# A change to a kernel

A Trainium2 kernel in raw Bass. Each change is traced through the code before it is run; then its result is given, and at the end why.

## The inputs

From the reference program:

~~~python
kernel_name = 'mk_xattn_ffn_d1_seqx_r4_92d52c'
~~~

The reference program's inputs, by name, type and shape:

~~~text
x: float32 [16, 256, 512]
ctx_2048: float32 [16, 256, 512]
L0_ffn_W1: float32 [2048, 512]
L0_ffn_W2: float32 [512, 2048]
~~~

## The kernel

This version passes the check below. Parts that the changes do not touch are left out, as marked.

~~~python
import concourse.bass as bass
from concourse import mybir
from contextlib import ExitStack
from struct import pack, unpack
B, S, D = 16, 256, 512
HEADS = 8
DH = S // HEADS
F = 2048
P = 128
TILES = B * S // P
TH = P // DH
NC = D // P
UNITS = NC * TH
FC = F // D
FG = F // P
RING = 4
MXB = 3
STB = 2
STACK = 16 * 3
EPS = 1e-5
EARLY = 2
MINUS_ONES = unpack("f", pack("HH", 0xBC00, 0xBC00))[0]
OFFSET = 1536.0
MAGIC = 1.5 * 2.0 ** 23 + 0x6600
LEVELS = 127.0
SCALE = DH ** -0.5
Q_UP = 2.0
K_UP = 2.0 ** 13
PLAN = dict(
# ... lines 30 to 32 left out
    aggregate=[-44],
    rstd=[-44],
    xn=[-42],
    key_scale=[-45],
    kh=[-38],
    qh=[-30],
    kl=[-36],
    ql=[-33],
    maxima=[-22, -22, -21, -20, -20, -18, -18, -14, -13, -12, -12, -11, -10, -9, -8, -7],
    ct=[-7],
    ct_evac=[-7],
    ct_low=[-5],
    values=[17, 19, 19, 19],
    sums=[4, 8, 9, 9, 10, 11, 11, 12],
    fold=[13],
    denominators=[19],
    invert=[17],
    attend=[20],
    residual=[19],
    norm2=[22],
    norm2b=[23],
    rstd2=[20],
    xn2=[20],
    absmax2=[25],
    scale2=[25],
    quantise=[25],
    xqt=[27],
    xqt_evac=[26],
# ... lines 61 to 64 left out
    hidden_scale=[34],
    hidden_quantise=[33, 33],
    ht=[36, 39],
    ht_evac=[36, 39],
    second=[38, 41, 41, 42],
    finish=[45],
    max_read=[-22, -21, -21, -20, -20, -18, -18, -13, -12, -11, -10, -10, -9, -8, -8, -8],
    key_scale_b=[-5],
# ... lines 73 to 82 left out
    key_rsqrt=[-48],
    load=[-41],
    load_v=[20],
    stack_qh=[-19],
    stack_kh=[-22],
    stack_ql=[-14],
    stack_kl=[-20],
    xr=[6],
    crow=[4],
    store=[56],
)
SHIFT = {}
WEIGHTS = dict(
    load=[-36, -32, -30, -27, -2, 3, 7, 18],
    rows=[-44, -32, -16, -7],
    abs=[-32, -30, -24, -18, -8, -3, 8, 11],
    sum=[-23, 12],
    sum_pe=[-23, 12],
    quantise=[-25, -20, -15, -7, 12, 15, 21, 23],
    convert=[-13, -9, -6, 4, 18, 21, 22, 24],
)
ORDER = {'pool': ['fold', 'hidden_quantise', 'quantise', 'sums', 'xn', 'residual', 'rstd', 'ql', 'finish', 'rstd2', 'xn2',
          'key_rsqrt'],
 'act': ['qh', 'quantise_act', 'tanh', 'kh', 'ht_evac', 'key_squares', 'ct_evac', 'rescale', 'xqt_evac'],
 'dve': ['absmax2', 'gate', 'aggregate', 'hidden_scale_b', 'norm2b', 'hidden_scale', 'scale2_b', 'scale2',
          'invert_b', 'ct_low', 'hidden_scale_d', 'invert_c', 'hidden_max', 'stats_x', 'max_read',
          'invert', 'norm2', 'hidden_scale_c', 'attend', 'key_scale_b', 'key_scale', 'kl', 'moments',
          'moments2'],
 'pe': ['maxima', 'ht', 'values', 'first', 'second', 'ct', 'key_norm', 'denominators', 'xqt'],
 'sp': ['stack_kh', 'xr', 'crow', 'load', 'load_v', 'store', 'stack_ql', 'stack_kl', 'stack_qh']}
def position(step, n, tile):
    return UNITS * tile + PLAN[step][n] + SHIFT.get(step, {}).get(tile, NONE)[n]
NONE = [0] * UNITS
DUE = {}
for _step in PLAN:
    for _tile in reversed(range(TILES)):
        for _n in range(len(PLAN[_step])):
            DUE.setdefault((_step, position(_step, _n, _tile)), []).append((_tile, (_n,) if len(PLAN[_step]) > 1 else ()))
def due(slot, u, step):
    return [(tile - slot.b, n) for tile, n in DUE.get((step, UNITS * slot.b + u), ())]
class Slot:
    def __init__(self, b):
        self.b = b
    def has(self, off):
        return 0 <= self.b + off < TILES
    def at(self, per_tile, off, more):
        return per_tile * (self.b + off) + more
    def lap(self, off, each):
        return each * ((self.b + off) // RING + 1)
    def half(self, off):
        return 16 * ((self.b + off) // 2 + 1)
    def ring(self, off):
        return (self.b + off) % RING
def wait(engine, sem, slot, per_tile, off, more):
    value = slot.at(per_tile, off, more)
    if value > 0:
        engine.wait_ge(sem, value)
def build(nc, x, ctx_in, values_t, w1t_in, w2t_in, out):
    f32 = mybir.dt.float32
    f16 = mybir.dt.float16
    ALU = mybir.AluOpType
    ACT = mybir.ActivationFunctionType
    AX = mybir.AxisListType
    x_t = x.rearrange("b (t p) d -> (b t) p d", p=P)
    xi_t = x.rearrange("b (t h j) d -> (b t) j h d", h=TH, j=DH)
    ci_t = ctx_in.rearrange("b (t h j) d -> (b t) j h d", h=TH, j=DH)
    o_t = out.rearrange("b (t p) d -> (b t) p d", p=P)
    stack = ExitStack()
    with stack:
        def sb(name, shape, dt):
            return stack.enter_context(nc.sbuf_tensor(name, shape, dt))
        def pb(name, shape, dt):
            return stack.enter_context(nc.psum_tensor(name, shape, dt))
        def sem(name):
            return stack.enter_context(nc.semaphore(name))
        xs = sb("xs", [P, RING, D], f32)
        xr = sb("xr", [P, 2, D], f32)
        cs = sb("cs", [P, RING, D], f32)
        xn = sb("xn", [P, 2, D], f32)
        qh = sb("qh", [P, 2, D], f16)
        ql = sb("ql", [P, 2, D], f16)
        kh = sb("kh", [P, 2, D], f16)
        kl = sb("kl", [P, 2, D], f16)
        ks = sb("ks", [P, RING, TH, D], f16)
        qs = sb("qs", [P, RING, TH, D], f16)
        squares = sb("squares", [P, D], f16)
        vt = sb("vt", [P, 2, NC, P], f32)
        probs = sb("probs", [P, NC, TH, D], f32)
        sums = sb("sums", [P, 3, TH, D], f32)
        dspread = sb("dspread", [P, D // DH, DH], f32)
        rspread = sb("rspread", [P, D // DH], f32)
        rden = sb("rden", [P, D], f32)
        att = sb("att", [P, 2, D], f32)
        xn2 = sb("xn2", [P, D], f32)
        xqt = sb("xqt", [P, NC, P], f16)
        late = sb("late", [P, 16 * D], f32)
        x1 = late[:, 0:RING * D].rearrange("p (r d) -> p r d", d=D)
        hu = late[:, RING * D:RING * D + F]
        xqm = late[:, 8 * D:10 * D].rearrange("p (r d) -> p r d", d=D)
        th = late[:, 10 * D:12 * D].rearrange("p (r d) -> p r d", d=D)
        ys = late[:, 12 * D:14 * D].rearrange("p (r d) -> p r d", d=D)
        hqt = late[:, 14 * D:16 * D].bitcast(f16).rearrange("p (g t) -> p g t", t=P)
        wraw = late[:, :]
        w1t = sb("w1t", [P, NC, F], f16)
        w2t = sb("w2t", [P, FG, D], f16)
        mx = sb("mx", [P, RING, P], f32)
        crow = sb("crow", [UNITS, 2, 2, P], f16)
        bn1 = sb("bn1", [P, RING, 6], f32)
        mv1 = sb("mv1", [P, RING, 2], f32)
# ... lines 192 to 198 left out
        half = sb("half", [P, 1], f32)
        ones = sb("ones", [P, P], f32)
        idf = sb("idf", [P, P], f32)
        idh = sb("idh", [P, P], f16)
        NEGMU, VEPS, RSTD, KSUM, _, KCLAMP, INVK, ESC = range(8)
        AM, AMC, SQ, HZ = range(3, 7)
        HMAX, HS, HR, QS, FO = range(5)
        def low_half(ap):
            return ap.bitcast(f16).rearrange("p (c two) -> p c two", two=2)[:, :, 0]
# ... lines 208 to 210 left out
        bank_a = pb("bank_a", [P, D], f32)
        bank_b = pb("bank_b", [P, D], f32)
        x_loaded = [sem(f"x_loaded{r}") for r in range(RING)]
        c_loaded = [sem(f"c_loaded{r}") for r in range(RING)]
# ... lines 215 to 255 left out
        kh_done = sem("kh_done")
        qh_done = sem("qh_done")
        mx_done = sem("mx_done")
        max_done = sem("max_done")
        ct_done = sem("ct_done")
        ct_evac = sem("ct_evac")
        ct_low = sem("ct_low")
        vt_loaded = [sem(f"vt_loaded{r}") for r in range(2)]
        st_done = sem("st_done")
        exp_done = sem("exp_done")
        pv_done = sem("pv_done")
        sum_done = sem("sum_done")
        sum_folded = sem("sum_folded")
        dn_done = sem("dn_done")
        xqt_done = sem("xqt_done")
        xqt_evac = sem("xqt_evac")
        f1_done = sem("f1_done")
        tanh_done = sem("tanh_done")
        gate_done = sem("gate_done")
        hq_done = sem("hq_done")
        hqa_done = sem("hqa_done")
        ht_done = sem("ht_done")
        ht_evac = sem("ht_evac")
        f2_done = sem("f2_done")
        y_scaled = sem("y_scaled")
        y_done = sem("y_done")
        w_loaded = [[sem(f"w_loaded{k}{q}") for q in range(NC)] for k in range(2)]
        w_abs = sem("w_abs")
        w_step = sem("w_step")
        WS = 4
        w_quant = [sem(f"w_quant{k}") for k in range(2)]
        w_sum = sem("w_sum")
        w_conv = sem("w_conv")
        block = stack.enter_context(nc.Block())
        @block.sync
        def _(sp):
            def fetch(slot, off):
                r = slot.ring(off)
                t = slot.at(1, off, 0)
                wait(sp, kl_done, slot, 1, off - RING, 1)
                sp.dma_start(cs[:, r, :], ci_t[t, :, :, :]).then_inc(c_loaded[r], 16)
                wait(sp, xn_done, slot, 1, off - RING, 1)
                sp.dma_start(xs[:, r, :], xi_t[t, :, :, :]).then_inc(x_loaded[r], 16)
            def load(slot, off):
                if slot.b + off >= EARLY:
                    fetch(slot, off)
            def load_values(slot, off):
                k = slot.ring(off) % 2
                wait(sp, pv_done, slot, NC, off - 2, NC)
                sp.dma_start(vt[:, k, :, :], values_t[slot.at(1, off, 0), :, :, :]).then_inc(vt_loaded[k], 16)
            def stack_rows(slot, off, part, done, dst, groups, stacked):
                r, k = slot.ring(off), slot.ring(off) % 2
                wait(sp, st_done, slot, UNITS, off - RING, UNITS)
                wait(sp, done, slot, 1, off, 1)
                for g in groups:
                    sp.dma_start(dst[DH * g:DH * (g + 1), r, :, :], part[:, k, :]).then_inc(stacked[r], 16)
            def stack_qh(slot, off):
                stack_rows(slot, off, qh, qh_done, qs, (0, 1), q_stacked)
            def stack_kh(slot, off):
                stack_rows(slot, off, kh, kh_done, ks, (0, 2), k_stacked)
            def stack_ql(slot, off):
                stack_rows(slot, off, ql, ql_done, qs, (2,), q_stacked)
            def stack_kl(slot, off):
                stack_rows(slot, off, kl, kl_done, ks, (1,), k_stacked)
            def residual_rows(slot, off):
                k = slot.ring(off) % 2
                wait(sp, x1_done, slot, 1, off - 2, 1)
                sp.dma_start(xr[:, k, :], x_t[slot.at(1, off, 0), :, :]).then_inc(xr_loaded[k], 16)
            def maxima_rows(slot, off):
                r, k = slot.ring(off), slot.ring(off) % 2
                wait(sp, ct_low, slot, 1, off, 1)
                for a in range(2):
                    sp.dma_start(qs[3 * DH + a:3 * DH + a + 1, r, :, :].rearrange("o h m -> o (h m)"), crow[:, k, a, :]).then_inc(c_stacked[r], 16)
            def store(slot, off):
                k = slot.ring(off) % 2
                wait(sp, y_done, slot, 1, off, 1)
                sp.dma_start(o_t[slot.at(1, off, 0), :, :], ys[:, k, :]).then_inc(y_stored[k], 16)
            def weights_load(k, q):
                part = slice(q * F, (q + 1) * F)
                if k == 1:
                    sp.wait_ge(w_conv, q + 1)
                sp.dma_start(wraw[:, part], (w1t_in, w2t_in)[k][:, part]).then_inc(w_loaded[k][q], 16)
            weights = [(WEIGHTS["load"][NC * k + q], weights_load, k, q) for k in range(2) for q in range(NC)]
            def run(slot):
                steps = {"load": load, "load_v": load_values, "stack_qh": stack_qh, "stack_kh": stack_kh, "stack_ql": stack_ql,
                         "stack_kl": stack_kl, "xr": residual_rows, "crow": maxima_rows, "store": store}
                for u in range(UNITS):
                    for name in ORDER["sp"]:
                        for off, number in due(slot, u, name):
                            steps[name](slot, off, *number)
                    for at, step, *which in weights:
                        if at == UNITS * slot.b + u:
                            step(*which)
            for r in range(2):
                sp.sem_inc(y_stored[r], 16)
            for t in range(EARLY):
                fetch(Slot(t), 0)
            for b in range(-6, TILES + 8):
                run(Slot(b))
            for r in range(2):
                sp.wait_ge(y_stored[r], 16 * (TILES // 2 + 1))
        def users(*steps):
            order = sorted((position(step, n, t), ORDER["pe"].index(step), -t, n, step, done, per_tile * t + m)
                           for step, n, done, per_tile, m in steps for t in range(TILES))
            return {(step, n, -t): (before[5], before[6]) for before, (_, _, t, n, step, _, _) in zip(order, order[1:])}
        BANK_A = users(("key_norm", 0, key_clamped, 1, 1), ("ht", 0, ht_evac, 2, 1), ("ht", 1, ht_evac, 2, 2),
                       ("ct", 0, ct_low, 1, 1), ("xqt", 0, xqt_evac, 1, 1),
                       ("first", 1, gate_done, FC, 2), ("first", 3, gate_done, FC, 4))
        BANK_B = users(("denominators", 0, dn_spread, 1, 1), ("first", 0, gate_done, FC, 1), ("first", 2, gate_done, FC, 3),
                       ("second", 0, y_scaled, 1, 1))
        def bank_free(engine, users, slot, off, step, n=0):
            if (step, n, slot.b + off) in users:
                engine.wait_ge(*users[step, n, slot.b + off])
        @block.gpsimd
        def _(pool):
            pool.memset(idf[:, :], 0.0).then_inc(consts0, 1)
            pool.memset(idh[:, :], 0.0).then_inc(consts0, 1)
            pool.memset(ones[:, :], 1.0).then_inc(consts, 1)
            pool.memset(half[:, :], -0.5).then_inc(consts, 1)
            pool.memset(mx[:, :, :], 0.0).then_inc(consts, 1)
# ... lines 376 to 379 left out
            pool.wait_ge(consts, 5)
            def rstd(slot, off):
                sm = sm1[:, slot.ring(off), :]
                wait(pool, x_moments, slot, 2, off, 2)
                pool.tensor_tensor(sm[:, RSTD:RSTD + 1], sm[:, VEPS:VEPS + 1], half[:, :], ALU.pow).then_inc(x_rstd, 1)
            def key_rsqrt(slot, off):
                sm = sm1[:, slot.ring(off), :]
                wait(pool, key_clamped, slot, 1, off, 1)
                pool.tensor_tensor(sm[:, INVK:INVK + 1], sm[:, KCLAMP:KCLAMP + 1], half[:, :], ALU.pow).then_inc(k_rsqrt, 1)
            def normalise(slot, off):
                r, k = slot.ring(off), slot.ring(off) % 2
                sm = sm1[:, r, :]
                wait(pool, x_rstd, slot, 1, off, 1)
                wait(pool, qh_done, slot, 1, off - 2, 1)
                pool.tensor_scalar(xn[:, k, :], xs[:, r, :], sm[:, NEGMU:NEGMU + 1], sm[:, RSTD:RSTD + 1],
                                   ALU.add, ALU.mult).then_inc(xn_done, 1)
            def query_low(slot, off):
                k = slot.ring(off) % 2
                wait(pool, qh_done, slot, 1, off, 1)
                if slot.has(off - 2):
                    pool.wait_ge(q_stacked[slot.ring(off - 2)], slot.lap(off - 2, STACK))
                pool.tensor_tensor(ql[:, k, :], xn[:, k, :], qh[:, k, :], ALU.subtract).then_inc(ql_done, 1)
            def pair_sum(slot, off, n):
                pair, h = divmod(n, TH)
                if h == 0:
                    if pair == 0:
                        wait(pool, dn_done, slot, 1, off - 2, 1)
                    else:
                        wait(pool, sum_folded, slot, 16, off - 1, 16)
                wait(pool, exp_done, slot, UNITS, off, TH * (2 * pair + 1) + h + 1)
                pool.tensor_tensor(sums[:, (slot.ring(off) % 2, 2)[pair], h, :], probs[:, 2 * pair, h, :], probs[:, 2 * pair + 1, h, :],
                                   ALU.add).then_inc(sum_done, 1)
            def fold(slot, off):
                wait(pool, sum_done, slot, 2 * TH, off, 2 * TH)
                pool.dma_start(sums[:, slot.ring(off) % 2, :, :], sums[:, 2, :, :], accum_op=ALU.add).then_inc(sum_folded, 16)
            def residual(slot, off):
                r = slot.ring(off)
                wait(pool, attended, slot, 1, off, 1)
                if slot.b + off == 0:
                    pool.wait_ge(w_conv, NC + 1)
                pool.wait_ge(xr_loaded[r % 2], slot.half(off))
                pool.tensor_tensor(x1[:, r, :], att[:, r % 2, :], xr[:, r % 2, :], ALU.add).then_inc(x1_done, 1)
            def rstd2(slot, off):
                sm = sm2[:, slot.ring(off), :]
                wait(pool, x1_moments, slot, 2, off, 2)
                pool.tensor_tensor(sm[:, RSTD:RSTD + 1], sm[:, VEPS:VEPS + 1], half[:, :], ALU.pow).then_inc(x1_rstd, 1)
            def normalise2(slot, off):
                r = slot.ring(off)
                sm = sm2[:, r, :]
                wait(pool, x1_rstd, slot, 1, off, 1)
                pool.tensor_scalar(xn2[:, :], x1[:, r, :], sm[:, NEGMU:NEGMU + 1], sm[:, RSTD:RSTD + 1],
                                   ALU.add, ALU.mult).then_inc(xn2_done, 1)
            def quantise(slot, off):
                r = slot.ring(off)
                if slot.b + off == 0:
                    pool.wait_ge(w_conv, NC + 3)
                wait(pool, token_scale, slot, 1, off, 1)
                pool.tensor_scalar(xqm[:, r % 2, :], xn2[:, :], sm2[:, r, SQ:SQ + 1], MAGIC, ALU.mult, ALU.add).then_inc(xqm_done, 1)
            def hidden_quantise(slot, off, n):
                if n == 0:
                    wait(pool, hidden_factor, slot, 1, off, 1)
                part = hu[:, 2 * n * D:(2 * n + 1) * D]
                pool.tensor_scalar(part, part, sm3[:, slot.ring(off), QS:QS + 1], MAGIC,
                                   ALU.mult, ALU.add).then_inc(hq_done, 1)
            def finish(slot, off):
                r, k = slot.ring(off), slot.ring(off) % 2
                wait(pool, y_scaled, slot, 1, off, 1)
                pool.tensor_tensor(ys[:, k, :], ys[:, k, :], x1[:, r, :], ALU.add).then_inc(y_done, 1)
            def weights_round(q):
                part = wraw[:, q * F:(q + 1) * F]
                pool.wait_ge(w_step, WS)
                pool.tensor_scalar(part, part, wst[:, 0, 7:8], MAGIC, ALU.mult, ALU.add).then_inc(w_quant[0], 1)
                pool.wait_ge(w_quant[0], 2 * q + 1)
                pool.tensor_scalar(part, part, MAGIC + 1.0, MAGIC - 1.0, ALU.min, ALU.max).then_inc(w_quant[0], 1)
            weights = [(WEIGHTS["quantise"][q], weights_round, q) for q in range(NC)]
            def run(slot):
                steps = {"residual": residual, "rstd2": rstd2, "xn2": normalise2, "quantise": quantise,
                         "hidden_quantise": hidden_quantise, "rstd": rstd,
                         "key_rsqrt": key_rsqrt, "xn": normalise, "ql": query_low, "finish": finish,
                         "sums": pair_sum, "fold": fold}
                for u in range(UNITS):
                    for name in ORDER["pool"]:
                        for off, number in due(slot, u, name):
                            steps[name](slot, off, *number)
                    for at, step, *which in weights:
                        if at == UNITS * slot.b + u:
                            step(*which)
            for b in range(-6, TILES + 8):
                run(Slot(b))
        @block.scalar
        def _(act):
            def exp(slot, u):
                c, h = divmod(u, TH)
                r = slot.ring(0)
                if u == 0:
                    wait(act, k_exponent, slot, 1, 0, 1)
                if h == 0:
                    wait(act, pv_done, slot, NC, -1, c + 1)
                wait(act, sum_done, slot, 2 * TH, -1, TH * (c // 2) + h + 1)
                wait(act, st_done, slot, UNITS, 0, u + 1)
                act.activation(probs[:, c, h, :], st[slot.at(UNITS, 0, u) % STB][:, :], ACT.Exp, scale=sm1[:, r, ESC:ESC + 1]).then_inc(exp_done, 1)
            def key_squares(slot, off):
                r = slot.ring(off)
                act.wait_ge(c_loaded[r], slot.lap(off, 16))
                wait(act, sq_done, slot, 1, off, 0)
                act.activation(squares[:, :], cs[:, r, :], ACT.Square, accum_out=sm1[:, r, KSUM:KSUM + 1]).then_inc(sq_done, 1)
            def key_high(slot, off):
                r, k = slot.ring(off), slot.ring(off) % 2
                if slot.has(off - 2):
                    act.wait_ge(k_stacked[slot.ring(off - 2)], slot.lap(off - 2, STACK))
                wait(act, k_rsqrt, slot, 1, off, 1)
                act.activation(kh[:, k, :], cs[:, r, :], ACT.Copy, scale=sm1[:, r, INVK:INVK + 1]).then_inc(kh_done, 1)
            def query_high(slot, off):
                k = slot.ring(off) % 2
                if slot.has(off - 2):
                    act.wait_ge(q_stacked[slot.ring(off - 2)], slot.lap(off - 2, STACK))
                wait(act, xn_done, slot, 1, off, 1)
                act.copy(qh[:, k, :], xn[:, k, :]).then_inc(qh_done, 1)
            def hidden_evac(slot, off, g):
                if slot.b + off == 0 and g == 0:
                    act.wait_ge(w_conv, 2 * NC)
                wait(act, ht_done, slot, 2, off, g + 1)
                act.activation(hqt[:, FG // 2 * g:FG // 2 * (g + 1), :], bank_a[:, :].bitcast(f16).rearrange("p (c t) -> p c t", t=P),
                               ACT.Copy, bias=-OFFSET).then_inc(ht_evac, 1)
            def hidden_quantise_act(slot, off, n):
                part = hu[:, (2 * n + 1) * D:(2 * n + 2) * D]
                wait(act, hidden_factor, slot, 1, off, 1)
                act.activation(part, part, ACT.Copy, bias=MAGIC, scale=sm3[:, slot.ring(off), QS:QS + 1]).then_inc(hqa_done, 1)
            def maxima_evac(slot, off):
                wait(act, ct_done, slot, 1, off, 1)
                if slot.has(off - 2):
                    act.wait_ge(c_stacked[slot.ring(off - 2)], slot.lap(off - 2, 32))
                act.copy(crow[:, slot.ring(off) % 2, 0, :], bank_a[0:UNITS, 0:P]).then_inc(ct_evac, 1)
            def tokens_evac(slot, off):
                wait(act, xqt_done, slot, 1, off, 1)
                act.activation(xqt[:, :, :], bank_a[:, 0:D // 2].bitcast(f16).rearrange("p (c t) -> p c t", t=P),
                               ACT.Copy, bias=-OFFSET).then_inc(xqt_evac, 1)
            def tanh(slot, off, fc):
                bank = (bank_b, bank_a)[fc % 2]
                wait(act, f1_done, slot, FC, off, fc + 1)
                wait(act, gate_done, slot, FC, off, fc - 1)
                if fc == 0:
                    wait(act, token_step, slot, 1, off, 1)
                act.activation(th[:, fc % 2, :], bank[:, :], ACT.Tanh,
                               scale=sm2[:, slot.ring(off), HZ:HZ + 1]).then_inc(tanh_done, 1)
            def rescale(slot, off):
                r, k = slot.ring(off), slot.ring(off) % 2
                wait(act, f2_done, slot, FC, off, FC)
                wait(act, out_factor, slot, 1, off, 1)
                act.wait_ge(y_stored[k], slot.half(off))
                act.activation(ys[:, k, :], bank_b[:, :], ACT.Copy, scale=sm3[:, r, FO:FO + 1]).then_inc(y_scaled, 1)
            def weights_abs(k, q):
                act.wait_ge(w_loaded[k][q], 16)
                if q + k:
                    act.wait_ge(w_abs, NC * k + q)
                act.activation(w2t[:, 0:NC, :], wraw[:, q * F:(q + 1) * F].rearrange("p (c d) -> p c d", d=D), ACT.Abs,
                               accum_out=wst[:, k, q:q + 1]).then_inc(w_abs, 1)
            def weights_convert(k, q):
                act.wait_ge(w_quant[k], 2 * q + 2)
                dst = w1t[:, q:q + 1, :].rearrange("p c f -> p (c f)") if k == 0 else w2t[:, NC * q:NC * (q + 1), :].rearrange("p g d -> p (g d)")
                act.activation(dst, low_half(wraw[:, q * F:(q + 1) * F]), ACT.Copy, bias=-OFFSET).then_inc(w_conv, 1)
            weights = ([(WEIGHTS["abs"][NC * k + q], weights_abs, k, q) for k in range(2) for q in range(NC)] +
                       [(WEIGHTS["convert"][NC * k + q], weights_convert, k, q) for k in range(2) for q in range(NC)])
            def run(slot):
                steps = {"ct_evac": maxima_evac, "key_squares": key_squares,
                         "kh": key_high, "qh": query_high, "ht_evac": hidden_evac,
                         "xqt_evac": tokens_evac, "tanh": tanh, "rescale": rescale,
                         "quantise_act": hidden_quantise_act}
                for u in range(UNITS):
                    if slot.has(0):
                        exp(slot, u)
                    for name in ORDER["act"]:
                        for off, number in due(slot, u, name):
                            steps[name](slot, off, *number)
                    for at, step, *which in weights:
                        if at == UNITS * slot.b + u:
                            step(*which)
            for b in range(-6, TILES + 8):
                run(Slot(b))
        @block.vector
        def _(dve):
            def stats_x(slot, off):
                r = slot.ring(off)
                dve.wait_ge(x_loaded[r], slot.lap(off, 16))
                dve.bn_stats(bn1[:, r, :], xs[:, r, :]).then_inc(x_stats, 1)
            def aggregate(slot, off):
                r = slot.ring(off)
                sm = sm1[:, r, :]
                wait(dve, x_stats, slot, 1, off, 1)
                dve.bn_aggr(mv1[:, r, :], bn1[:, r, :]).then_inc(x_aggregated, 1)
            def moments(slot, off):
                r = slot.ring(off)
                sm = sm1[:, r, :]
                wait(dve, x_aggregated, slot, 1, off, 1)
                dve.tensor_scalar(sm[:, NEGMU:NEGMU + 1], mv1[:, r, 0:1], -1.0, None, ALU.mult).then_inc(x_moments, 1)
                dve.tensor_scalar(sm[:, VEPS:VEPS + 1], mv1[:, r, 1:2], EPS, Q_UP ** -2, ALU.add, ALU.mult).then_inc(x_moments, 1)
            def key_scale(slot, off):
                sm = sm1[:, slot.ring(off), :]
                wait(dve, norm_done, slot, 1, off, 1)
                dve.tensor_scalar(sm[:, KCLAMP:KCLAMP + 1], bank_a[:, 0:1], 1e-30, K_UP ** -2, ALU.max, ALU.mult).then_inc(key_clamped, 1)
            def key_scale_b(slot, off):
                sm = sm1[:, slot.ring(off), :]
                wait(dve, key_clamped, slot, 1, off, 1)
                wait(dve, k_rsqrt, slot, 1, off, 1)
                dve.tensor_scalar(sm[:, ESC:ESC + 1], sm[:, KCLAMP:KCLAMP + 1], sm[:, INVK:INVK + 1], SCALE / Q_UP,
                                  ALU.mult, ALU.mult).then_inc(k_exponent, 1)
            def key_low(slot, off):
                r, k = slot.ring(off), slot.ring(off) % 2
                wait(dve, kh_done, slot, 1, off, 1)
                dve.scalar_tensor_tensor(out=kl[:, k, :], in0=cs[:, r, :], scalar=sm1[:, r, INVK:INVK + 1],
                                         in1=kh[:, k, :], op0=ALU.mult, op1=ALU.subtract).then_inc(kl_done, 1)
            def maximum(slot, off, m):
                c, h = divmod(m, TH)
                wait(dve, mx_done, slot, UNITS, off, m + 1)
                dve.reduce_max(mx[:, slot.ring(off), NC * h + c:NC * h + c + 1], mxp[slot.at(UNITS, off, m) % MXB][:, :], axis=AX.X).then_inc(max_done, 1)
            def maximum_low(slot, off):
                k = slot.ring(off) % 2
                wait(dve, ct_evac, slot, 1, off, 1)
                dve.tensor_tensor(crow[:, k, 1, :], bank_a[0:UNITS, 0:P], crow[:, k, 0, :], ALU.subtract).then_inc(ct_low, 1)
            def invert(slot, off):
                wait(dve, dn_done, slot, 1, off, 1)
                dve.transpose(dspread[:, :, :].rearrange("p a b -> p (a b)"), bank_b[:, :]).then_inc(dn_spread, 1)
            def invert_b(slot, off):
                wait(dve, dn_spread, slot, 1, off, 1)
                dve.reciprocal(rspread[:, :], dspread[:, :, 0]).then_inc(dn_inverted, 1)
            def invert_c(slot, off):
                wait(dve, dn_inverted, slot, 1, off, 1)
                dve.transpose(rden[:, :], rspread[:, :].unsqueeze(2).to_broadcast([P, D // DH, DH])).then_inc(rden_done, 1)
            def attend(slot, off):
                k = slot.ring(off) % 2
                wait(dve, pv_done, slot, NC, off, NC)
                wait(dve, rden_done, slot, 1, off, 1)
                dve.tensor_tensor(att[:, k, :], pv[:, :], rden[:, :], ALU.mult).then_inc(attended, 1)
            def norm2(slot, off):
                r = slot.ring(off)
                wait(dve, x1_done, slot, 1, off, 1)
                dve.bn_stats(bn2[:, r, :], x1[:, r, :]).then_inc(x1_stats, 1)
            def norm2b(slot, off):
                r = slot.ring(off)
                sm = sm2[:, r, :]
                wait(dve, x1_stats, slot, 1, off, 1)
                dve.bn_aggr(mv2[:, r, :], bn2[:, r, :]).then_inc(x1_aggregated, 1)
            def moments2(slot, off):
                r = slot.ring(off)
                sm = sm2[:, r, :]
                wait(dve, x1_aggregated, slot, 1, off, 1)
                dve.tensor_scalar(sm[:, NEGMU:NEGMU + 1], mv2[:, r, 0:1], -1.0, None, ALU.mult).then_inc(x1_moments, 1)
                dve.tensor_scalar(sm[:, VEPS:VEPS + 1], mv2[:, r, 1:2], EPS, None, ALU.add).then_inc(x1_moments, 1)
            def absmax2(slot, off):
                sm = sm2[:, slot.ring(off), :]
                wait(dve, xn2_done, slot, 1, off, 1)
                dve.tensor_reduce(out=sm[:, AM:AM + 1], in_=xn2[:, :], axis=AX.X, op=ALU.max,
                                  apply_absolute_value=True).then_inc(token_max, 1)
            def scale2(slot, off):
                sm = sm2[:, slot.ring(off), :]
                wait(dve, token_max, slot, 1, off, 1)
                dve.tensor_scalar(sm[:, AMC:AMC + 1], sm[:, AM:AM + 1], 1e-5, 1.0 / LEVELS, ALU.max, ALU.mult).then_inc(token_clamped, 1)
            def scale2_b(slot, off):
                sm = sm2[:, slot.ring(off), :]
                wait(dve, token_clamped, slot, 1, off, 1)
                dve.reciprocal(sm[:, SQ:SQ + 1], sm[:, AMC:AMC + 1]).then_inc(token_scale, 1)
                dve.tensor_scalar(sm[:, HZ:HZ + 1], sm[:, AMC:AMC + 1], wst[:, 0, 8:9], None, ALU.mult).then_inc(token_step, 1)
            def gate(slot, off, fc):
                bank = (bank_b, bank_a)[fc % 2]
                w = slice(fc * D, (fc + 1) * D)
                if fc == 0:
                    wait(dve, ht_done, slot, 2, off - 1, 2)
                wait(dve, tanh_done, slot, FC, off, fc + 1)
                dve.scalar_tensor_tensor(out=hu[:, w], in0=th[:, fc % 2, :], scalar=1.0, in1=bank[:, :],
                                         op0=ALU.add, op1=ALU.mult).then_inc(gate_done, 1)
            def hidden_max(slot, off, fc):
                wait(dve, gate_done, slot, FC, off, fc + 1)
                dve.tensor_reduce(out=hmx[:, slot.ring(off), fc:fc + 1], in_=hu[:, fc * D:(fc + 1) * D], axis=AX.X, op=ALU.max,
                                  apply_absolute_value=True).then_inc(hidden_parts, 1)
            def hidden_scale(slot, off):
                r = slot.ring(off)
                sm = sm3[:, r, :]
                wait(dve, hidden_parts, slot, 4, off, 4)
                dve.tensor_reduce(out=sm[:, HMAX:HMAX + 1], in_=hmx[:, r, :], axis=AX.X, op=ALU.max).then_inc(hidden_peak, 1)
            def hidden_scale_b(slot, off):
                r = slot.ring(off)
                sm = sm3[:, r, :]
                hz = sm2[:, r, HZ:HZ + 1]
                wait(dve, hidden_peak, slot, 1, off, 1)
                dve.tensor_scalar(sm[:, HS:HS + 1], sm[:, HMAX:HMAX + 1], hz, 1e-5, ALU.mult, ALU.max).then_inc(hidden_clamped, 1)
            def hidden_scale_c(slot, off):
                sm = sm3[:, slot.ring(off), :]
                wait(dve, hidden_clamped, slot, 1, off, 1)
                dve.reciprocal(sm[:, HR:HR + 1], sm[:, HS:HS + 1]).then_inc(hidden_inverted, 1)
            def hidden_scale_d(slot, off):
                r = slot.ring(off)
                sm = sm3[:, r, :]
                hz = sm2[:, r, HZ:HZ + 1]
                wait(dve, hidden_inverted, slot, 1, off, 1)
                dve.tensor_scalar(sm[:, QS:QS + 1], sm[:, HR:HR + 1], LEVELS, hz, ALU.mult, ALU.mult).then_inc(hidden_factor, 1)
                dve.tensor_scalar(sm[:, FO:FO + 1], sm[:, HS:HS + 1], wst[:, 1, 8:9], None, ALU.mult).then_inc(out_factor, 1)
            def weights_scale(k):
                w = wst[:, k, :]
                dve.wait_ge(w_abs, NC * (k + 1))
                dve.tensor_reduce(out=w[:, 4:5], in_=w[:, 0:4], axis=AX.X, op=ALU.add).then_inc(w_step, 1)
                dve.wait_ge(w_sum, k + 1)
                dve.tensor_scalar(w[:, 6:7], pv[:, 0:1], 1.0 / (F * D), 1e-5, ALU.mult, ALU.max).then_inc(w_step, 1)
                dve.wait_ge(w_step, WS * k + 2)
                dve.reciprocal(w[:, 7:8], w[:, 6:7]).then_inc(w_step, 1)
                dve.tensor_scalar(w[:, 8:9], w[:, 6:7], (0.5, 1.0 / LEVELS)[k], None, ALU.mult).then_inc(w_step, 1)
            def weights_clamp(q):
                part = wraw[:, q * F:(q + 1) * F]
                dve.wait_ge(w_step, 2 * WS)
                dve.tensor_scalar(part, part, wst[:, 1, 7:8], 1.0, ALU.mult, ALU.min).then_inc(w_quant[1], 1)
                dve.wait_ge(w_quant[1], 2 * q + 1)
                dve.tensor_scalar(part, part, -1.0, MAGIC, ALU.max, ALU.add).then_inc(w_quant[1], 1)
            def weights_rows(k):
                rows = ks[3 * DH:P, k, :, :].rearrange("p h m -> p (h m)").bitcast(f32)
                dve.memset(rows, MINUS_ONES).then_inc(minus_ones, 1)
# ... lines 694 to 696 left out
            def run(slot):
                steps = {"max_read": maximum, "ct_low": maximum_low,
                         "hidden_scale": hidden_scale, "hidden_scale_b": hidden_scale_b,
                         "hidden_scale_c": hidden_scale_c, "hidden_scale_d": hidden_scale_d, "norm2b": norm2b,
                         "moments2": moments2, "absmax2": absmax2, "scale2": scale2, "scale2_b": scale2_b,
                         "gate": gate, "invert": invert, "invert_b": invert_b, "invert_c": invert_c,
                         "attend": attend, "norm2": norm2, "hidden_max": hidden_max, "key_scale": key_scale,
                         "key_scale_b": key_scale_b, "kl": key_low, "stats_x": stats_x, "aggregate": aggregate,
                         "moments": moments}
                for u in range(UNITS):
                    for name in ORDER["dve"]:
                        for off, number in due(slot, u, name):
                            steps[name](slot, off, *number)
                    for at, step, *which in weights:
                        if at == UNITS * slot.b + u:
                            step(*which)
            for b in range(-6, TILES + 8):
                run(Slot(b))
        @block.tensor
        def _(pe):
            pe.wait_ge(consts, 5)
            def scores(slot, u):
                c, h = divmod(u, TH)
                r = slot.ring(0)
                if u == 0:
                    if slot.b < RING:
                        pe.wait_ge(minus_ones, slot.b + 1)
                    pe.wait_ge(c_stacked[r], slot.lap(0, 32))
                wait(pe, exp_done, slot, UNITS, 0, u + 1 - STB)
                pe.matmul(st[slot.at(UNITS, 0, u) % STB][:, :], ks[0:3 * DH + 2, r, h, c * P:(c + 1) * P], qs[0:3 * DH + 2, r, h, :],
                          start=True, stop=True).then_inc(st_done, 1)
            def maxima(slot, off, m):
                c, h = divmod(m, TH)
                r = slot.ring(off)
                if m == 0:
                    pe.wait_ge(k_stacked[r], slot.lap(off, STACK))
                    pe.wait_ge(q_stacked[r], slot.lap(off, STACK))
                wait(pe, max_done, slot, UNITS, off, m + 1 - MXB)
                pe.matmul(mxp[slot.at(UNITS, off, m) % MXB][:, :], qs[0:3 * DH, r, h, c * P:(c + 1) * P], ks[0:3 * DH, r, h, :],
                          start=True, stop=True).then_inc(mx_done, 1)
            def values(slot, off, c):
                k = slot.ring(off) % 2
                wait(pe, exp_done, slot, UNITS, off, TH * (c + 1))
                if c == 0:
                    if slot.b + off == 0:
                        pe.wait_ge(w_step, 2 * WS)
                    pe.wait_ge(vt_loaded[k], slot.half(off))
                    wait(pe, attended, slot, 1, off - 1, 1)
                for h in range(TH):
                    last = pe.matmul(pv[DH * h:DH * (h + 1), :], vt[:, k, c, DH * h:DH * (h + 1)], probs[:, c, h, :],
                                     start=(c == 0), stop=(c == NC - 1), skip_group_check=True)
                last.then_inc(pv_done, 1)
            def denominators(slot, off):
                wait(pe, sum_folded, slot, 16, off, 16)
                bank_free(pe, BANK_B, slot, off, "denominators")
                for h in range(TH):
                    last = pe.matmul(bank_b[DH * h:DH * (h + 1), :], ones[:, 0:DH], sums[:, slot.ring(off) % 2, h, :],
                                     start=True, stop=True, skip_group_check=True)
                last.then_inc(dn_done, 1)
            def hidden_transpose(slot, off, g):
                wait(pe, hq_done, slot, 2, off, g + 1)
                wait(pe, hqa_done, slot, 2, off, g + 1)
                bank_free(pe, BANK_A, slot, off, "ht", g)
                for j in range(FG // 2):
                    f = FG // 2 * g + j
                    last = pe.transpose(bank_a[:, :].bitcast(f16)[:, j * P:(j + 1) * P],
                                        low_half(hu[:, f * P:(f + 1) * P]), idh[:, :])
                last.then_inc(ht_done, 1)
            def second(slot, off, g):
                if slot.b + off == 0:
                    pe.wait_ge(w_conv, NC + g + 1)
                wait(pe, ht_evac, slot, 2, off, g // 2 + 1)
                if g == 0:
                    bank_free(pe, BANK_B, slot, off, "second", 0)
                for j in range(NC):
                    f = NC * g + j
                    last = pe.matmul(bank_b[:, :], hqt[:, f, :], w2t[:, f, :], start=(f == 0), stop=(f == FG - 1))
                last.then_inc(f2_done, 1)
            def key_norm(slot, off):
                wait(pe, sq_done, slot, 1, off, 1)
                bank_free(pe, BANK_A, slot, off, "key_norm", 0)
                pe.matmul(bank_a[:, 0:1], ones[:, :], sm1[:, slot.ring(off), KSUM:KSUM + 1], start=True, stop=True).then_inc(norm_done, 1)
            def maxima_transpose(slot, off):
                wait(pe, max_done, slot, UNITS, off, UNITS)
                bank_free(pe, BANK_A, slot, off, "ct", 0)
                pe.transpose(bank_a[:, 0:P], mx[:, slot.ring(off), :], idf[:, :]).then_inc(ct_done, 1)
            def tokens_transpose(slot, off):
                wait(pe, xqm_done, slot, 1, off, 1)
                bank_free(pe, BANK_A, slot, off, "xqt", 0)
                for j in range(NC):
                    last = pe.transpose(bank_a[:, 0:D // 2].bitcast(f16)[:, j * P:(j + 1) * P],
                                        low_half(xqm[:, slot.ring(off) % 2, j * P:(j + 1) * P]), idh[:, :])
                last.then_inc(xqt_done, 1)
            def first(slot, off, fc):
                bank, before = ((bank_b, BANK_B), (bank_a, BANK_A))[fc % 2]
                if fc == 0:
                    if slot.b + off == 0:
                        pe.wait_ge(w_conv, NC)
                    wait(pe, xqt_evac, slot, 1, off, 1)
                bank_free(pe, before, slot, off, "first", fc)
                for j in range(NC):
                    last = pe.matmul(bank[:, :], xqt[:, j, :], w1t[:, j, fc * D:(fc + 1) * D], start=(j == 0), stop=(j == NC - 1))
                last.then_inc(f1_done, 1)
            def weights_sum(k):
                pe.wait_ge(w_step, WS * k + 1)
                pe.matmul(pv[:, 0:1], ones[:, :], wst[:, k, 4:5], start=True, stop=True).then_inc(w_sum, 1)
            weights = [(WEIGHTS["sum_pe"][k], weights_sum, k) for k in range(2)]
            def run(slot):
                steps = {"maxima": maxima, "values": values, "denominators": denominators,
                         "key_norm": key_norm, "ct": maxima_transpose, "ht": hidden_transpose, "second": second,
                         "xqt": tokens_transpose, "first": first}
                for u in range(UNITS):
                    if slot.has(0):
                        scores(slot, u)
                    for name in ORDER["pe"]:
                        for off, number in due(slot, u, name):
                            steps[name](slot, off, *number)
                    for at, step, *which in weights:
                        if at == UNITS * slot.b + u:
                            step(*which)
            for b in range(-6, TILES + 8):
                run(Slot(b))
def kernel(x, ctx_2048, L0_ffn_W1, L0_ffn_W2):
# ... lines 820 to 825 left out
    for name, a in (("x", x), ("ctx", ctx_2048), ("values_t", tiles.transpose(0, 3, 2, 1)),
# ... lines 827 to 829 left out
        args.append(nc.dram_tensor(name, arrays[name].shape, mybir.dt.from_np(arrays[name].dtype), kind="ExternalInput").ap())
    args.append(nc.dram_tensor("out", x.shape, mybir.dt.float32, kind="ExternalOutput").ap())
# ... lines 832 to 834 left out
~~~

## The check

Each version is built for the chip and then run in the instruction-level simulator with its race detector on. The run must end, and the outputs must be finite and agree with the reference within bounds. A version can fail by a data race, a semaphore race, a deadlock, NaN or inf, wrong values, a read of memory that it has not written, or a refusal by the build. The simulator fills memory that was never written with NaN and refuses most reads of bytes that still belong to an earlier tile.

## Change 1, to the kernel above

~~~diff
--- before.py
+++ after.py
@@ -44,8 +44,7 @@
     ct_low=[-5],
     values=[17, 19, 19, 19],
     sums=[4, 8, 9, 9, 10, 11, 11, 12],
-    fold=[13],
-    denominators=[19],
+    denominators=[17, 17],
     invert=[17],
     attend=[20],
     residual=[19],
@@ -93,7 +92,7 @@
 )
 SHIFT = {}
 WEIGHTS = dict(
-    load=[-36, -32, -30, -27, -2, 3, 7, 18],
+    load=[-56, -55, -54, -53, -12, -8, -5, 5],
     rows=[-44, -32, -16, -7],
     abs=[-32, -30, -24, -18, -8, -3, 8, 11],
     sum=[-23, 12],
@@ -101,7 +100,7 @@
     quantise=[-25, -20, -15, -7, 12, 15, 21, 23],
     convert=[-13, -9, -6, 4, 18, 21, 22, 24],
 )
-ORDER = {'pool': ['fold', 'hidden_quantise', 'quantise', 'sums', 'xn', 'residual', 'rstd', 'ql', 'finish', 'rstd2', 'xn2',
+ORDER = {'pool': ['hidden_quantise', 'quantise', 'sums', 'xn', 'residual', 'rstd', 'ql', 'finish', 'rstd2', 'xn2',
           'key_rsqrt'],
  'act': ['qh', 'quantise_act', 'tanh', 'kh', 'ht_evac', 'key_squares', 'ct_evac', 'rescale', 'xqt_evac'],
  'dve': ['absmax2', 'gate', 'aggregate', 'hidden_scale_b', 'norm2b', 'hidden_scale', 'scale2_b', 'scale2',
@@ -168,7 +167,7 @@
         squares = sb("squares", [P, D], f16)
         vt = sb("vt", [P, 2, NC, P], f32)
         probs = sb("probs", [P, NC, TH, D], f32)
-        sums = sb("sums", [P, 3, TH, D], f32)
+        sums = sb("sums", [P, 2, TH, D], f32)
         dspread = sb("dspread", [P, D // DH, DH], f32)
         rspread = sb("rspread", [P, D // DH], f32)
         rden = sb("rden", [P, D], f32)
@@ -265,7 +264,6 @@
         exp_done = sem("exp_done")
         pv_done = sem("pv_done")
         sum_done = sem("sum_done")
-        sum_folded = sem("sum_folded")
         dn_done = sem("dn_done")
         xqt_done = sem("xqt_done")
         xqt_evac = sem("xqt_evac")
@@ -330,12 +328,6 @@
                 k = slot.ring(off) % 2
                 wait(sp, y_done, slot, 1, off, 1)
                 sp.dma_start(o_t[slot.at(1, off, 0), :, :], ys[:, k, :]).then_inc(y_stored[k], 16)
-            def weights_load(k, q):
-                part = slice(q * F, (q + 1) * F)
-                if k == 1:
-                    sp.wait_ge(w_conv, q + 1)
-                sp.dma_start(wraw[:, part], (w1t_in, w2t_in)[k][:, part]).then_inc(w_loaded[k][q], 16)
-            weights = [(WEIGHTS["load"][NC * k + q], weights_load, k, q) for k in range(2) for q in range(NC)]
             def run(slot):
                 steps = {"load": load, "load_v": load_values, "stack_qh": stack_qh, "stack_kh": stack_kh, "stack_ql": stack_ql,
                          "stack_kl": stack_kl, "xr": residual_rows, "crow": maxima_rows, "store": store}
@@ -343,9 +335,6 @@
                     for name in ORDER["sp"]:
                         for off, number in due(slot, u, name):
                             steps[name](slot, off, *number)
-                    for at, step, *which in weights:
-                        if at == UNITS * slot.b + u:
-                            step(*which)
             for r in range(2):
                 sp.sem_inc(y_stored[r], 16)
             for t in range(EARLY):
@@ -402,16 +391,10 @@
             def pair_sum(slot, off, n):
                 pair, h = divmod(n, TH)
                 if h == 0:
-                    if pair == 0:
-                        wait(pool, dn_done, slot, 1, off - 2, 1)
-                    else:
-                        wait(pool, sum_folded, slot, 16, off - 1, 16)
+                    wait(pool, dn_done, slot, 2, off - 1, pair + 1)
                 wait(pool, exp_done, slot, UNITS, off, TH * (2 * pair + 1) + h + 1)
-                pool.tensor_tensor(sums[:, (slot.ring(off) % 2, 2)[pair], h, :], probs[:, 2 * pair, h, :], probs[:, 2 * pair + 1, h, :],
+                pool.tensor_tensor(sums[:, pair, h, :], probs[:, 2 * pair, h, :], probs[:, 2 * pair + 1, h, :],
                                    ALU.add).then_inc(sum_done, 1)
-            def fold(slot, off):
-                wait(pool, sum_done, slot, 2 * TH, off, 2 * TH)
-                pool.dma_start(sums[:, slot.ring(off) % 2, :, :], sums[:, 2, :, :], accum_op=ALU.add).then_inc(sum_folded, 16)
             def residual(slot, off):
                 r = slot.ring(off)
                 wait(pool, attended, slot, 1, off, 1)
@@ -456,7 +439,7 @@
                 steps = {"residual": residual, "rstd2": rstd2, "xn2": normalise2, "quantise": quantise,
                          "hidden_quantise": hidden_quantise, "rstd": rstd,
                          "key_rsqrt": key_rsqrt, "xn": normalise, "ql": query_low, "finish": finish,
-                         "sums": pair_sum, "fold": fold}
+                         "sums": pair_sum}
                 for u in range(UNITS):
                     for name in ORDER["pool"]:
                         for off, number in due(slot, u, name):
@@ -528,6 +511,11 @@
                 wait(act, out_factor, slot, 1, off, 1)
                 act.wait_ge(y_stored[k], slot.half(off))
                 act.activation(ys[:, k, :], bank_b[:, :], ACT.Copy, scale=sm3[:, r, FO:FO + 1]).then_inc(y_scaled, 1)
+            def weights_load(k, q):
+                part = slice(q * F, (q + 1) * F)
+                if k == 1:
+                    act.wait_ge(w_conv, q + 1)
+                act.dma_start(wraw[:, part], (w1t_in, w2t_in)[k][:, part]).then_inc(w_loaded[k][q], 16)
             def weights_abs(k, q):
                 act.wait_ge(w_loaded[k][q], 16)
                 if q + k:
@@ -538,7 +526,8 @@
                 act.wait_ge(w_quant[k], 2 * q + 2)
                 dst = w1t[:, q:q + 1, :].rearrange("p c f -> p (c f)") if k == 0 else w2t[:, NC * q:NC * (q + 1), :].rearrange("p g d -> p (g d)")
                 act.activation(dst, low_half(wraw[:, q * F:(q + 1) * F]), ACT.Copy, bias=-OFFSET).then_inc(w_conv, 1)
-            weights = ([(WEIGHTS["abs"][NC * k + q], weights_abs, k, q) for k in range(2) for q in range(NC)] +
+            weights = ([(WEIGHTS["load"][NC * k + q], weights_load, k, q) for k in range(2) for q in range(NC)] +
+                       [(WEIGHTS["abs"][NC * k + q], weights_abs, k, q) for k in range(2) for q in range(NC)] +
                        [(WEIGHTS["convert"][NC * k + q], weights_convert, k, q) for k in range(2) for q in range(NC)])
             def run(slot):
                 steps = {"ct_evac": maxima_evac, "key_squares": key_squares,
@@ -597,7 +586,7 @@
                 wait(dve, ct_evac, slot, 1, off, 1)
                 dve.tensor_tensor(crow[:, k, 1, :], bank_a[0:UNITS, 0:P], crow[:, k, 0, :], ALU.subtract).then_inc(ct_low, 1)
             def invert(slot, off):
-                wait(dve, dn_done, slot, 1, off, 1)
+                wait(dve, dn_done, slot, 2, off, 2)
                 dve.transpose(dspread[:, :, :].rearrange("p a b -> p (a b)"), bank_b[:, :]).then_inc(dn_spread, 1)
             def invert_b(slot, off):
                 wait(dve, dn_spread, slot, 1, off, 1)
@@ -746,12 +735,13 @@
                     last = pe.matmul(pv[DH * h:DH * (h + 1), :], vt[:, k, c, DH * h:DH * (h + 1)], probs[:, c, h, :],
                                      start=(c == 0), stop=(c == NC - 1), skip_group_check=True)
                 last.then_inc(pv_done, 1)
-            def denominators(slot, off):
-                wait(pe, sum_folded, slot, 16, off, 16)
-                bank_free(pe, BANK_B, slot, off, "denominators")
+            def denominators(slot, off, pair):
+                wait(pe, sum_done, slot, 2 * TH, off, TH * (pair + 1))
+                if pair == 0:
+                    bank_free(pe, BANK_B, slot, off, "denominators", 0)
                 for h in range(TH):
-                    last = pe.matmul(bank_b[DH * h:DH * (h + 1), :], ones[:, 0:DH], sums[:, slot.ring(off) % 2, h, :],
-                                     start=True, stop=True, skip_group_check=True)
+                    last = pe.matmul(bank_b[DH * h:DH * (h + 1), :], ones[:, 0:DH], sums[:, pair, h, :],
+                                     start=(pair == 0), stop=(pair == 1), skip_group_check=True)
                 last.then_inc(dn_done, 1)
             def hidden_transpose(slot, off, g):
                 wait(pe, hq_done, slot, 2, off, g + 1)
~~~

### Trace

1. The hunks, in order.
- `PLAN`: `fold` goes; `denominators=[19]` becomes `[17, 17]`.
- `WEIGHTS["load"]` gets earlier positions.
- `ORDER["pool"]` loses `fold`.
- `sums` shrinks from 3 to 2 planes.
- Semaphore `sum_folded` goes.
- SP loses `weights_load` and its dispatch loop.
- `pair_sum` waits on `dn_done` at two per tile and writes `sums[:, pair]`; the `fold` function and its step entry go.
- ACT gains `weights_load`, on `wraw` and `w_loaded`.
- `invert` waits for `dn_done` at 2 per tile.
- PE `denominators` runs per pair, accumulating in `bank_b`.

2. Constants: DH = 32, TH = 4, NC = 4, UNITS = 16, FC = 4, TILES = 32. `DUE` appends `(_n,)` when a plan has more than one entry, so `denominators(slot, off, pair)` receives 0 and then 1 for the same tile at position 16t+17, which is slot t+1, u = 1. Both calls sit in one due list, so no other PE step comes between them. Removed names: the printed users of `sum_folded` were `pair_sum`, `fold` and `denominators`, and all are rewritten or gone. `fold` leaves the plan, the order and the steps dictionary together.

3. `sums` reuse: does the pool overwrite a plane that PE still reads? The wait is `wait(pool, dn_done, slot, 2, off - 1, pair + 1)`, value 2(t-1)+pair+1.
- Tile 0: -1 and 0, both skipped, first use.
- Tile 1: 1 and 2.
- Tile 10: 19 and 20.
- Tile 31: 61 and 62.

PE increments `dn_done` on the last of four matmuls per pair: tile t pair 0 gives 2t+1, pair 1 gives 2t+2. The value awaited for tile t is exactly the completion of tile t-1's read of that same plane. The TensorE page of the Trainium skill says matmuls complete in program order, so the increment on the last one covers all four. The later h = 1..3 writes follow on the pool queue behind the h = 0 wait. Closed.

4. Does PE read finished sums? `wait(pe, sum_done, slot, 2 * TH, off, TH * (pair + 1))` gives 4 and 8 for tile 0, 84 and 88 for tile 10, 252 and 256 for tile 31. `pair_sum` increments once per h in order n = 0..7, so 8t+4 covers pair 0 and 8t+8 covers pair 1. All four h slices of each plane are written first. The increments come from one engine only, so no other increment can meet a value early.

5. `probs` lifetime: `exp` for tile t+1 waits `sum_done` at 8t + 4(c//2) + h + 1. The removed fold never read `probs`, and `sum_done` still counts eight per tile. `pv_done` protects the values read. Nothing moved there.

6. Accumulation: `start=(pair == 0)`, `stop=(pair == 1)`, four h outputs in partitions 32h..32h+31 of `bank_b`. Would the `start` for h = 1 erase bits for h = 0? The PSUM page of the Trainium skill gives the zero region as the bank times the written 32-partition quadrants, so the four groups are independent. Pair 1 then adds on bits set by pair 0. The result is ones times the sum over both planes, which is the full denominator formerly made by the DMA add. The operands keep their fp32 shape, 128 by 32 against 128 by 512, one bank wide.

7. Early read of a half sum: `invert` waits `wait(dve, dn_done, slot, 2, off, 2)`, value 2t+2, reached only after pair 1. The intermediate 2t+1 is consumed only by the pool, which does not touch `bank_b`. So no DVE read overlaps a PE write of the bank.

8. `bank_b` handover: `BANK_B` lists `("denominators", 0, dn_spread, 1, 1)`; `position` uses entry 0, which is 17. The lookup in `bank_free` uses n = 0, under `if pair == 0`. The sorted key (position, PE order index, -t, n) matches how `run` walks u, `ORDER["pe"]`, and reversed tiles. `second` occupies 38 to 42, which is 6 to 10 modulo 16; denominators at 1 modulo 16 does not land inside that open group. `dn_spread` still rises once per tile. The chain is regenerated, so moving 19 to 17 keeps it in program order.

9. Does 17 create a cycle? `values` c = 0 is also at 17 and precedes `denominators` in `ORDER["pe"]`, so `exp(t+1, 0)`, which needs `pv_done` 4t+1, is not behind the new wait. The wait for 8t+8 needs the pool at 16t+12, which needs `exp(t, 15)` on ACT at 16t+15, which needs `scores` at PE 16t+15. All lie before PE 16t+17.
PE work now behind the wait includes `scores(t+1, 2)` and `(t+1, 3)`, `values` 1..3 at 19, maxima of tile t+2 at 16t+18 and 16t+19. The matching `max_read` for m = 7 is at -13, 16t+19. The sums chain needs none of these. Other pool work before 16t+12 includes `residual` of tile t-1 at 16t+3, which needs `invert` at DVE 16t+1 and `attend` at 16t+4, fed by PE `values` at 16t+3; `quantise` of t-1 at 16t+9 needs DVE at 16t+10; `xn` of t+3 at 16t+6 needs `qh_done` of t+1, long past.

10. The predecessor may be `first` fc = 2 of tile t-1, released by `gate_done`. The positions of `first`, `tanh` and `gate` are in lines 61 to 64, left out. `hidden_scale=[34]` and `xqt=[27]` bracket them. If `first` 2 were at 34 or 35 with its gate before `invert` on DVE, the new order could lock; the printed lines do not show such a placement, and `hidden_quantise` at 33 speaks for earlier. This stays open but unlikely.

11. Weight loads on ACT, issue order: k = 0 at -56 to -53, ahead of abs at -32, -30, -24, -18, and inside the loop that starts at -96. For k = 1, `act.wait_ge(w_conv, q + 1)` is met by converts on this same queue at -13, -9, -6, 4, against loads at -12, -8, -5, 5. Each convert is issued first, so ACT does not wait on a future instruction of its own. Loads precede their abs: -12 before -8, -8 before -3, -5 before 8, 5 before 11. At -8 both `weights_load(1, 1)` and `weights_abs(1, 0)` are due; the load comes first in the list and waits for convert 1 from -9. No block.

12. Does the moved DMA race on `wraw`? The same wait orders it behind the convert that last reads that quarter, and abs and rounding precede that convert by `w_abs`, `w_step` and `w_quant`. Each quarter keeps its own `w_loaded[k][q]`. The later views of `late` remain held back by `w_conv` waits in `residual`, `quantise` and `hidden_evac`. The DMA page of the Trainium skill lists ACT as an HWDGE issuer, and this is a plain same-shape load. SP loses only waits, so nothing there can newly stall. At -56 no printed writer touches `late`; pool lines 376 to 379 are left out.

13. Weighing: the riskiest new access is the pool's write of `sums[:, pair]` for the next tile, closed by the `dn_done` wait at 2(t-1)+pair+1; next is the split accumulation, closed by `invert` waiting 2t+2. What remains is the hidden placement of `first` and `gate`, where a deadlock is the only visible route. The forecast is a pass.

Verdict before the run: it passes the check (chance of passing: 87 in 100).

### Result

The version passed the check.

## Why change 1 passed

A near version deadlocked:

~~~text
DeadlockException: Deadlock detected!
simulate(): machine quiescent with 14 timeline(s) still parked — deadlock:
  Core 0: ACT waits for an instruction of its own.
  Core 0: ACT is stuck at I-2301 (EventSemaphore, just before kernel.py:523): w_loaded10 (Sem190) is 0 and must be >= 16. ACT I-2311 (DMACopy, kernel.py:518) would add 16, but comes 6 instructions after this wait, on the same engine.
  Core 0: PE is stuck at I-8429 (Matmult, kernel.py:724): max_done (Sem163) is 17 and must be >= 18. DVE I-5313 (TensorReduce, kernel.py:583) would add 1, but comes 1 instruction after I-5311, where DVE is stuck; 494 more instructions would add to it.
[cut]
~~~

From that version to this one:

~~~diff
--- before.py
+++ after.py
@@ -93,5 +93,5 @@
 SHIFT = {}
 WEIGHTS = dict(
-    load=[-56, -55, -54, -53, -3, 5, 8, 19],
+    load=[-56, -55, -54, -53, -12, -8, -5, 5],
     rows=[-44, -32, -16, -7],
     abs=[-32, -30, -24, -18, -8, -3, 8, 11],
~~~

Moving `weights_load` from SP to ACT puts each load on the queue of its own consumer, `weights_abs`, which begins with `act.wait_ge(w_loaded[k][q], 16)`. On SP a load scheduled later than its abs only delayed ACT: the passing kernel had second-matrix loads at -2, 3, 7, 18 against abs at -8, -3, 8, 11. On ACT such a load can never issue.

The line that keeps it right is `load=[-56, -55, -54, -53, -12, -8, -5, 5]`. Each load now precedes its abs: -12 before -8, -8 before -3, -5 before 8, 5 before 11. The loads also come after the converts they await through `act.wait_ge(w_conv, q + 1)`: -13, -9, -6, 4. At -8, where `weights_load(1, 1)` meets `weights_abs(1, 0)`, the loads stand first in `weights`.

The near version had -3, 5, 8, 19. Its `weights_abs(1, 0)` at -8 waited for a load due at -3, and the message says so: `w_loaded10` is 0, and the DMACopy that would add 16 comes 6 instructions later on the same engine. The PE and DVE stalls are likely consequences. The rule, from code and message: an in-order queue cannot wait for its own later instruction.

On a chip. No chip run of this version is shown, and a pass in the simulator leaves that open.

The trace in hindsight. Step 11 decided it: it pairs every second-matrix load with its convert and its abs, and settles the tie at -8. Step 13 ranked the `sums` reuse as the riskiest access; the near run shows that the load order was the edge.

Step 12 is false in "SP loses only waits": SP also loses the eight `sp.dma_start(wraw[:, part], ...)` issues. Its conclusion that SP cannot newly stall there still holds.

Step 10 rested on the left-out positions of `first` and `gate`, and its "unlikely" was a guess; the pass settles that this order does not lock in the simulator. Step 12 left the pool's left-out lines open; the race detector reported nothing there. The accumulation in steps 6 and 7 agrees with the PSUM page's quadrant rule.

To carry over. When a DMA start moves onto the queue of the engine that waits for its semaphore, check for each transfer that it is issued before that wait and after every increment it awaits from the same queue, ties in the schedule included.
